# A change to a kernel

A Trainium2 kernel in raw Bass. Each change is traced through the code before it is run; then its result is given, and at the end why.

## The inputs

The reference program's inputs, by name, type and shape:

~~~text
x: float32 [4, 512, 256]
ctx_1024: float32 [4, 512, 256]
g_xattn: float32 [1]
g_ffn: float32 [1]
L0_xattn_Wq: float32 [256, 256]
L0_xattn_bq: float32 [256]
L0_xattn_Wk: float32 [256, 256]
L0_xattn_bk: float32 [256]
L0_xattn_Wv: float32 [256, 256]
L0_xattn_bv: float32 [256]
L0_xattn_Wo: float32 [256, 256]
L0_xattn_bo: float32 [256]
L0_ffn_w_router: float32 [256, 8]
L0_ffn_fc1_w: float32 [8, 256, 512]
L0_ffn_fc2_w: float32 [8, 256, 256]
L0_ffn_gate_w: float32 [256, 512]
L0_ffn_up_w: float32 [256, 512]
L0_ffn_down_w: float32 [512, 256]
~~~

## The kernel

This version passes the check below. Parts that the changes do not touch are left out, as marked.

~~~python
from contextlib import ExitStack
import concourse.bass as bass
from concourse import mybir
P = 128
ALU = mybir.AluOpType
ACT = mybir.ActivationFunctionType
AX = mybir.AxisListType
F32 = mybir.dt.float32
BF16 = mybir.dt.bfloat16
U32 = mybir.dt.uint32
I32 = mybir.dt.int32
def flamingo_layer(nc, x, ctxT, g_xattn, g_ffn, WqT, bq, WkT, bk, WvT, bv, WoT, bo,
                   w_router, fc1_w, fc2_w, gate_w, up_w, down_w, out):
    B, S, D = x.shape
    H = 16
    DK = D // H
    T = B * S
    NT = T // P
    TB = S // P
    DC = D // P
    E = fc1_w.shape[0]
    I2 = fc1_w.shape[2]
    IE = I2 // 2
    ISH = gate_w.shape[1]
    IC = ISH // P
    G = 4
    NG = H // G
    GROUPS = B * NG
    TERMS = 6
    Q_PART = [0, 1, 2, 0, 1, 0]
    K_PART = [0, 0, 0, 1, 1, 2]
    KS = TERMS * DK
    KM = KS + 2
    VW = 2 * DK
    VS = DK + 1
    VROW = (H - 1) * VS + VW
    SLOTS = (2 * T + E * (P - 1)) // P
    UN = 3
    assert SLOTS % UN == 0
    PASSES = SLOTS // UN
    EPS = 1e-5
    q_scr = nc.dram_tensor("q_parts", (B, 3, D, S), BF16, kind="Internal").ap()
    k_scr = nc.dram_tensor("k_parts", (B, 3, D, S), BF16, kind="Internal").ap()
    CAP = T + P
    SPARE = SLOTS - 2 * T // P
    ROWS = E * CAP + SPARE * P
    slot_x = nc.dram_tensor("slot_x", (ROWS, D), F32, kind="Internal").ap()
    slot_y = nc.dram_tensor("slot_y", (SLOTS * P, D), F32, kind="Internal").ap()
    with ExitStack() as stack:
        def sb(name, shape, dt=F32):
            return stack.enter_context(nc.sbuf_tensor(name, shape, dt))
        def sem(name):
            return stack.enter_context(nc.semaphore(name))
        def sems(name, n):
            return [sem(f"{name}{i}") for i in range(n)]
        ident = sb("ident", [P, P])
        before = sb("before", [P, P])
        less = sb("less", [P, 2, P], BF16)
        ones = sb("ones", [P, P])
        W = {n: sb(f"w_{n}", [P, DC, D]) for n in "qkvo"}
# ... lines 61 to 69 left out
        gates = sb("gates", [P, 2])
        tg = sb("tg", [P, 2])
        X = sb("X", [P, NT, D])
        CH = sb("CH", [P, NT, D])
        ZERO = sb("ZERO", [P, D])
        stats = sb("stats", [P, NT, 6])
        mv = sb("mv", [P, NT, 2])
        var_eps = sb("var_eps", [P, NT])
# ... lines 78 to 81 left out
        R3 = sb("R3", [P, 8192])
        R4 = sb("R4", [P, NT * VROW + 1024])
        PS = stack.enter_context(nc.psum_tensor("PS", [P, 8, 512], F32))
        fc1 = R3[:, :].rearrange("p (c e n) -> p c e n", c=DC, e=E)
        XN = R2[:, 0:2048].rearrange("p (s t d) -> p s t d", s=2, t=TB)
        XNT = R2[:, 2048:4096].rearrange("p (s c n) -> p s c n", s=2, c=DC)
        CT = R2[:, 4096:6144].rearrange("p (s c n) -> p s c n", s=2, c=DC)
        QP = R3[:, 5120:8192].bitcast(BF16).rearrange("p (j a n) -> p j a n", j=4, a=3)
        QS = [R1[:, 1024 * g:1024 * (g + 1)].bitcast(BF16).rearrange("p (h n) -> p h n", h=G) for g in range(NG)]
        KST = [R1[:, 4096 + 1024 * g:4096 + 1024 * (g + 1)].bitcast(BF16).rearrange("p (h n) -> p h n", h=G)
               for g in range(NG)]
        PT = R2[:, :].rearrange("p (k h n) -> p k h n", k=TB, h=G)
        VA = R4[:, 0:NT * VROW].rearrange("p (t w) -> p t w", t=NT)
        OT = [R4[:, NT * VROW + 512 * i:NT * VROW + 512 * (i + 1)] for i in range(2)]
# ... lines 96 to 98 left out
        CTT = R2[:, 0:2048].rearrange("p (s c n) -> p s c n", s=2, c=DC)
        AO = R2[:, 2048:4096].rearrange("p (s n) -> p s n", s=4)
        CTT0 = R1[:, 5120:6144].rearrange("p (c n) -> p c n", c=DC)
        AO0 = R1[:, 4096:5120].rearrange("p (s n) -> p s n", s=2)
        H2T = R1[:, 0:4096].rearrange("p (c n) -> p c n", c=DC)
        SG = R2[:, 4096:5120].rearrange("p (s n) -> p s n", s=2)
        HS = R1[:, 4096:8192].rearrange("p (s c n) -> p s c n", s=2, c=IC)
        XG = R4[:, 0:768].rearrange("p (s d) -> p s d", s=UN)
        XGT = R4[:, 768:1536].rearrange("p (s d) -> p s d", s=UN)
        HE = R4[:, 1536:2304].rearrange("p (s d) -> p s d", s=UN)
        HET = R4[:, 2304:3072].rearrange("p (s d) -> p s d", s=UN)
        SE = R2[:, 5120:5888].rearrange("p (s d) -> p s d", s=UN)
        YE = R2[:, 5888:6656].rearrange("p (s d) -> p s d", s=UN)
        NGA = 8
        GA = R3[:, 0:2 * NGA * D].rearrange("p (s k d) -> p s k d", s=NGA, k=2)
        FO = R3[:, 4096:4096 + NGA * D].rearrange("p (s d) -> p s d", s=NGA)
        LG = sb("LG", [P, NT, E])
        mx8 = sb("mx8", [P, NT, 8])
        ix8 = sb("ix8", [P, NT, 8], U32)
        ixf = sb("ixf", [P, NT, 2])
        io8 = sb("io8", [P, E])
        io16 = sb("io16", [P, NT])
        io40 = sb("io40", [P, SLOTS])
        ecap = sb("ecap", [P, E])
        OH = sb("OH", [P, NT, 2, E])
        OHS = sb("OHS", [P, NT, E])
        PRE = sb("PRE", [P, NT + 1, E])
        RK = sb("RK", [P, TB, E])
        PM = sb("PM", [P, NT, 2, E])
        posf = sb("posf", [P, NT, 2])
        pos = sb("pos", [P, NT, 2], U32)
        back = sb("back", [P, NT, 2])
        pos_y = sb("pos_y", [P, NT, 2], U32)
        cnt_gt = sb("cnt_gt", [P, E, NT])
        tl = sb("tl", [P, 4, E])
        shift = sb("shift", [P, 2, E])
        hop = sb("hop", [1, E])
        ge = sb("ge", [1, 2, SLOTS, E])
        eidf = sb("eidf", [1, SLOTS])
        rowf = sb("rowf", [1, SLOTS])
        eid = sb("eid", [1, SLOTS], I32)
        row = sb("row", [1, SLOTS], I32)
        pad = sb("pad", [1, E], I32)
        sc = sb("sc", [P, 4, NT])
        scg = sb("scg", [P, 2, NT])
# ... lines 144 to 165 left out
        h2_ready, h2_t, h2t_ready, lg_done, lg_ready = (sem(n) for n in ("h2_ready", "h2_t", "h2t_ready", "lg_done", "lg_ready"))
        dve_route, chosen, ranked, placed = sem("dve_route"), sem("chosen"), sem("ranked"), sem("placed")
        counted, table_ready, gap_ready, exp_sc = sem("counted"), sem("table_ready"), sem("gap_ready"), sem("exp_sc")
        pos_y_ready = sem("pos_y_ready")
        zero_ready, zero_out, padded, scattered = sem("zero_ready"), sem("zero_out"), sem("padded"), sem("scattered")
        gu_done, silu_ready, hs_ready, down_done, base_ready = (sem(n) for n in ("gu_done", "silu_ready", "hs_ready", "down_done", "base_ready"))
        xg_in = sems("xg_in", UN)
        xg_t, xgt_ready, h1_done, se_ready, he_ready, he1 = (sem(n) for n in ("xg_t", "xgt_ready", "h1_done", "se_ready", "he_ready", "he1"))
        he_t, het_ready, y_done, y_ready = (sem(n) for n in ("he_t", "het_ready", "y_done", "y_ready"))
        y_out = sems("y_out", UN)
        ga_in = sems("ga_in", 2 * NGA)
        fo1, fo_ready = sem("fo1"), sem("fo_ready")
        fo_out = sems("fo_out", NGA)
        block = stack.enter_context(nc.Block())
        def wait(eng, s, n):
            if not isinstance(n, int) or n > 0:
                eng.wait_ge(s, n)
        def over_slots(eng, step):
            for it in range(2):
                for u in range(UN):
                    step(it, u, it == 0, False)
            with eng.Fori(2, PASSES - 1) as it:
                for u in range(UN):
                    step(it, u, False, False)
            for u in range(UN):
                step(PASSES - 1, u, False, True)
        EARLY = 4 * G
        def smax_schedule(i, kt):
            s = 4 * i + 6 + kt
            return s if s < GROUPS * G else None
        OUT_AT = TB + 1
        M2_AT = 2 * TB + 2
        BE = B - 2
        COMBINED = ((0, 1, 2, 2), (2, 2, 2, 0))
        AHEAD = 2
        def qk_bank(b, j):
            return 2 + j if b < B - 1 or j < 2 else j - 2
        def smax_bank(n):
            return 4 + n % 2 if n < EARLY else 3 + n % 3
        def ctt(b, c):
            return CTT[:, b % 2, c, :] if b else CTT0[:, c, :]
        def ctt_bank(b, c):
            return c if b else 4 + c
        def wo_bank(b, h):
            return 2 + h if b else 4 + h
        @block.sync
        def _(sp):
# ... lines 213 to 220 left out
            def store_parts(b):
                for j in range(4):
                    dst = k_scr if j < 2 else q_scr
                    sp.wait_ge(q3_ready, 4 * b + j + 1)
                    sp.dma_start(dst[b, :, (j % 2) * P:(j % 2 + 1) * P, :].rearrange("a p n -> p a n"), QP[:, j, :, :])\
                      .then_inc(qp_out[j], 16)
            def parts_stored(b):
                for j in range(4):
                    sp.wait_ge(qp_out[j], 16 * (b + 1))
# ... lines 230 to 239 left out
            def load_max(i):
                for part, s in ((0, m1_ready), (1, m2_ready)):
                    sp.wait_ge(s, i + 1)
                    sp.dma_start(QS[i % NG][KS + part:KS + part + 1, :, :].rearrange("p h n -> p (h n)"),
                                 mparts[:, i % 2, part, :]).then_inc(m_in[i % 2], 16)
# ... lines 245 to 255 left out
            for i in range(GROUPS):
# ... lines 257 to 270 left out
                        sp.dma_start(fc2[:, c, e, :], fc2_w[e, c * P:(c + 1) * P, :].rearrange("e p n -> p e n"))\
                          .then_inc(w_in["fc2"], 16)
                if i == 2 + E // 2:
                    sp.wait_ge(zero_ready, 1)
                    sp.dma_start(slot_x[E * CAP:ROWS, :].rearrange("(n p) d -> p n d", p=P),
                                 ZERO[:, :].unsqueeze(1).to_broadcast([P, SPARE, D])).then_inc(zero_out, 16)
            pad_row = [sp.alloc_register(f"pad_row_{e}") for e in range(E)]
            load_row = [sp.alloc_register(f"load_row_{u}") for u in range(UN)]
            def rows_at(register, last):
                return bass.ds(sp.snap(register, min_val=0, max_val=last), P)
            sp.wait_ge(table_ready, 3)
            for e in range(E):
                sp.reg_load(pad_row[e], pad[0:1, e:e + 1])
                sp.dma_start(slot_x[rows_at(pad_row[e], E * CAP - P), :], ZERO[:, :]).then_inc(padded, 16)
            for u in range(UN):
                sp.reg_load(load_row[u], row[0:1, u:u + 1])
            sp.wait_ge(zero_out, 16)
            sp.wait_ge(padded, 16 * E)
            sp.wait_ge(scattered, 16 * 2 * NT)
            for u in range(UN):
                sp.dma_start(XG[:, u, :], slot_x[rows_at(load_row[u], ROWS - P), :]).then_inc(xg_in[u], 16)
            def slot_dmas(it, u, first, last):
                j = it * UN + u
                if not last:
                    sp.reg_load(load_row[u], row[0:1, bass.ds(j + UN, 1)])
                    sp.wait_ge(xg_t, j + 1)
                    sp.dma_start(XG[:, u, :], slot_x[rows_at(load_row[u], ROWS - P), :]).then_inc(xg_in[u], 16)
                if not (first and u < 2):
                    store_result(j - 2, (u - 2) % UN)
            def store_result(j, u):
                sp.wait_ge(y_ready, j + 1)
                sp.dma_start(slot_y[bass.ds(j * P, P), :], YE[:, u, :]).then_inc(y_out[u], 16)
            over_slots(sp, slot_dmas)
            for j in (SLOTS - 2, SLOTS - 1):
                store_result(j, j % UN)
            for t in range(NT):
                b, q = divmod(t, TB)
                sp.wait_ge(fo_ready, t + 1)
                sp.dma_start(out[b, q * P:(q + 1) * P, :], FO[:, t % NGA, :]).then_inc(fo_out[t % NGA], 16)
            for n in range(NGA):
                sp.wait_ge(fo_out[n], 16 * (NT // NGA))
        @block.gpsimd
        def _(pool):
            nc.gpsimd.memset(ident[:, :], 0.0).then_inc(const_ready, 1)
            nc.gpsimd.memset(before[:, :], 1.0).then_inc(const_ready, 1)
            nc.gpsimd.memset(ones[:, :], 1.0).then_inc(consts, 1)
            nc.gpsimd.memset(minus_half[:, :], -0.5).then_inc(consts, 1)
            nc.gpsimd.memset(ZERO[:, :], 0.0).then_inc(zero_ready, 1)
            pool.wait_ge(const_ready, 2)
            nc.gpsimd.affine_select(out=ident[:, :], in_=ident[:, :], compare_op=ALU.not_equal, fill=1.0, base=0,
                                    pattern=[[-1, P]], channel_multiplier=1).then_inc(consts, 1)
            nc.gpsimd.affine_select(out=before[:, :], in_=before[:, :], compare_op=ALU.is_gt, fill=0.0, base=0,
                                    pattern=[[1, P]], channel_multiplier=-1).then_inc(consts, 1)
            nc.gpsimd.iota(io8[:, :], [[1, E]], base=0, channel_multiplier=0,
                           allow_small_or_imprecise_dtypes=True).then_inc(consts, 1)
            nc.gpsimd.iota(io16[:, :], [[P, NT]], base=0, channel_multiplier=0,
                           allow_small_or_imprecise_dtypes=True).then_inc(consts, 1)
            nc.gpsimd.iota(io40[:, :], [[1, SLOTS]], base=0, channel_multiplier=0,
                           allow_small_or_imprecise_dtypes=True).then_inc(consts, 1)
            nc.gpsimd.iota(ecap[:, :], [[CAP, E]], base=0, channel_multiplier=0,
                           allow_small_or_imprecise_dtypes=True).then_inc(consts, 1)
            nc.gpsimd.memset(PRE[:, 0, :], 0.0).then_inc(consts, 1)
            nc.gpsimd.memset(VA[:, :, :], 1.0).then_inc(va_ones, 1)
            pool.wait_ge(consts, 3)
            nc.gpsimd.tensor_scalar(less[:, 0, :], ident[:, :], -1.0, None, ALU.mult).then_inc(less_ready, 1)
            nc.gpsimd.tensor_scalar(less[:, 1, :], ident[:, :], -4.0, None, ALU.mult).then_inc(less_ready, 1)
            pool.wait_ge(va_ones, 1)
            for b in range(B):
                pool.wait_ge(ln_ve, b + 1)
                sl = slice(b * TB, (b + 1) * TB)
                nc.gpsimd.tensor_tensor(rstd[:, sl], var_eps[:, sl], minus_half[:, sl], ALU.pow).then_inc(ln_rstd, 1)
            for g in range(NG):
                pool.wait_ge(kones, g) if g else pool.wait_ge(ln_rstd, B)
                nc.gpsimd.memset(KST[g][KS:KM, :, :], 1.0).then_inc(kones, 1)
            pool.wait_ge(kones, NG)
            def rstd_second(b):
                pool.wait_ge(ln_ve, B + b + 1)
                sl = slice(b * TB, (b + 1) * TB)
                nc.gpsimd.tensor_tensor(rstd[:, sl], var_eps[:, sl], minus_half[:, sl], ALU.pow).then_inc(ln_rstd, 1)
            def scatter(b):
                pool.wait_ge(placed, b + 1)
                for t in range(b * TB, (b + 1) * TB):
                    for k in range(2):
                        nc.gpsimd.indirect_dma_start(slot_x, bass.IndirectOffsetOnAxis(ap=pos[:, t, k:k + 1], axis=0),
                                                     CH[:, t, :], None).then_inc(scattered, 16)
            for b in range(B - 1):
                rstd_second(b)
            scatter(0)
            rstd_second(B - 1)
            for b in range(1, B):
                scatter(b)
            pool.wait_ge(pos_y_ready, 1)
            for u in range(UN):
                pool.wait_ge(y_out[u], 16 * (SLOTS // UN))
            for t in range(NT):
                for k in range(2):
                    if t >= NGA:
                        pool.wait_ge(fo_ready, t - NGA + 1)
                    nc.gpsimd.indirect_dma_start(GA[:, t % NGA, k, :], None, slot_y,
                                                 bass.IndirectOffsetOnAxis(ap=pos_y[:, t, k:k + 1], axis=0))\
                        .then_inc(ga_in[2 * (t % NGA) + k], 16)
        @block.scalar
        def _(act):
            act.dma_start(X[:, 0:TB, :], x[0].rearrange("(t p) d -> p t d", p=P)).then_inc(x_in[0], 16)
# ... lines 375 to 383 left out
            def xnt_copy(b):
                if b >= 2:
                    act.wait_ge(qk_done, 4 * (b - 1))
                for c in range(DC):
                    act.wait_ge(xt_done, 2 * b + c + 1)
                    nc.scalar.copy(XNT[:, b % 2, c, :], PS[:, c, :]).then_inc(xnt_ready, 1)
            def bias_of(j):
                return bias_sc[:, 1 - j // 2, j % 2:j % 2 + 1]
            def scale_of(j):
                return 1.0 if j < 2 else 0.25
            def first_part(b, j):
                act.wait_ge(qk_done, 4 * b + j + 1)
                if b:
                    act.wait_ge(qp_out[j], 16 * b)
                nc.scalar.activation(QP[:, j, 0, :], PS[:, qk_bank(b, j), :], ACT.Identity, bias=bias_of(j),
                                     scale=scale_of(j)).then_inc(q1_ready, 1)
            def second_part(b, j):
                act.wait_ge(less1_done, 4 * b + j + 1)
                nc.scalar.activation(QP[:, j, 1, :], PS[:, qk_bank(b, j), :], ACT.Identity, bias=bias_of(j),
                                     scale=scale_of(j)).then_inc(q2_ready, 1)
# ... lines 404 to 419 left out
            def m_first(i):
                act.wait_ge(mt_done, i + 1)
                if i >= 2:
                    act.wait_ge(m_in[i % 2], 32 * (i // 2))
                nc.scalar.copy(mparts[:, i % 2, 0, :], PS[0:G * TB, 7, 0:P]).then_inc(m1_ready, 1)
            def out_copy(i):
                act.wait_ge(pv_done, TB * (i + 1))
                if i >= 2:
                    act.wait_ge(ot_t, i - 1)
                nc.scalar.copy(OT[i % 2], PS[:, 6, :]).then_inc(ot_ready, 1)
# ... lines 430 to 443 left out
            def ctt_first(b):
                act.wait_ge(ct_t, 2 * b + 1)
                if b >= 2:
                    act.wait_ge(wo_done, 2 * (b - 1))
                nc.scalar.copy(CTT[:, b % 2, 0, :], PS[:, 0, :]).then_inc(ctt_ready, 1)
            def h2t_first(b):
                act.wait_ge(h2_t, 2 * b + 1)
                nc.scalar.copy(H2T[:, 0, b * S:(b + 1) * S], PS[:, 4, :]).then_inc(h2t_ready, 1)
            def silu(b, c):
                n = IC * b + c
                act.wait_ge(gu_done, n + 1)
                if n >= 2:
                    act.wait_ge(hs_ready, n - 1)
                nc.scalar.activation(SG[:, n % 2, :], PS[:, 2 * (n % 2), :], ACT.Silu).then_inc(silu_ready, 1)
# ... lines 458 to 475 left out
            def hidden_copy(j, u):
                act.wait_ge(he_t, j + 1)
                nc.scalar.copy(HET[:, u, :], PS[:, 4, 0:IE]).then_inc(het_ready, 1)
# ... lines 479 to 494 left out
        def _(dve):
# ... lines 496 to 504 left out
            def normalise(b, n0, dst, ready):
                dve.wait_ge(ln_rstd, n0 + b + 1)
                for t in range(TB):
                    tt = b * TB + t
                    nc.vector.tensor_scalar(dst(t), X[:, tt, :], mv[:, tt, 0:1], rstd[:, tt:tt + 1],
                                            ALU.subtract, ALU.mult).then_inc(ready, 1)
            def one_max(n):
                s, qt = divmod(n, TB)
                i, j = divmod(s, G)
                dve.wait_ge(smax_done, n + 1)
                if n % 16 == 0 and i >= 2:
                    dve.wait_ge(mt_done, i - 1)
                nc.vector.tensor_reduce(nmax[:, i % 2, j * TB + qt:j * TB + qt + 1], PS[:, smax_bank(n), :], AX.X,
                                        ALU.max, negate=True).then_inc(max_ready, 1)
            early = iter(range(EARLY))
            def early_max(b):
                if b >= 3:
                    n = next(early, None)
                    if n is not None:
                        one_max(n)
            def third_part(b, j):
                dve.wait_ge(less2_done, 4 * b + j + 1)
                nc.vector.tensor_scalar(QP[:, j, 2, :], PS[:, qk_bank(b, j), :], 1.0 if j < 2 else 0.25,
                                        bias_sc[:, 1 - j // 2, j % 2:j % 2 + 1], ALU.mult, ALU.add).then_inc(q3_ready, 1)
# ... lines 529 to 561 left out
            def head_max(s):
                for qt in range(TB):
                    one_max(TB * s + qt)
            def m_second(i):
                dve.wait_ge(m1_ready, i + 1)
                nc.vector.tensor_tensor(mparts[:, i % 2, 1, :], PS[0:G * TB, 7, 0:P], mparts[:, i % 2, 0, :],
                                        ALU.subtract).then_inc(m2_ready, 1)
            def denominators(i):
                dve.wait_ge(ot_t, i + 1)
                if i >= 2:
                    dve.wait_ge(ctx_ready, i - 1)
                o = PS[:, 7, :].rearrange("p (q h w) -> p q h w", q=TB, h=G)
                nc.vector.reciprocal(rden[:, i % 2, :, :], o[:, :, :, DK]).then_inc(rden_ready, 1)
# ... lines 575 to 584 left out
            def ctt_second(b):
                dve.wait_ge(ct_t, 2 * b + 2)
                if b >= 2:
                    dve.wait_ge(wo_done, 2 * (b - 1))
                for c in range(DC) if b == 0 else (1,):
                    nc.vector.tensor_copy(ctt(b, c), PS[:, ctt_bank(b, c), :]).then_inc(ctt_ready, 1)
            def ao(n):
                return AO[:, n % 4, :] if n >= 2 else AO0[:, n, :]
# ... lines 593 to 606 left out
            def statistics(b):
                dve.wait_ge(x1_ready, 2 * b + 2)
                layernorm(b, B)
# ... lines 610 to 633 left out
            def h2t_second(b):
                dve.wait_ge(h2_t, 2 * b + 2)
                nc.vector.tensor_copy(H2T[:, 1, b * S:(b + 1) * S], PS[:, 5, :]).then_inc(h2t_ready, 1)
            def logits(b):
                dve.wait_ge(lg_done, b + 1)
                nc.vector.tensor_copy(LG[:, b * TB:(b + 1) * TB, :],
                                      PS[:, 6, 0:TB * E].rearrange("p (t e) -> p t e", t=TB)).then_inc(lg_ready, 1)
            def hidden(b, c):
                n = IC * b + c
                dve.wait_ge(silu_ready, n + 1)
                if b >= 2:
                    dve.wait_ge(down_done, 2 * (b - 1))
                nc.vector.tensor_tensor(HS[:, b % 2, c, :], SG[:, n % 2, :], PS[:, 2 * (n % 2) + 1, :], ALU.mult)\
                    .then_inc(hs_ready, 1)
            def shared_out(b, h):
                dve.wait_ge(down_done, 2 * b + h + 1)
                tt = slice(b * TB + 2 * h, b * TB + 2 * h + 2)
                nc.vector.scalar_tensor_tensor(out=X[:, tt, :], in0=PS[:, 6 + h, :].rearrange("p (t d) -> p t d", t=2),
                                               scalar=tg[:, 1:2], in1=X[:, tt, :], op0=ALU.mult, op1=ALU.add)\
                    .then_inc(base_ready, 1)
            chain = [0]
            def step(ins):
                chain[0] += 1
                ins.then_inc(dve_route, 1)
                dve.wait_ge(dve_route, chain[0])
            def many(instructions):
                for ins in instructions:
                    chain[0] += 1
                    ins.then_inc(dve_route, 1)
                dve.wait_ge(dve_route, chain[0])
            def choose(b):
                tiles = range(b * TB, (b + 1) * TB)
                sl = slice(b * TB, (b + 1) * TB)
                dve.wait_ge(lg_ready, b + 1)
                many(nc.vector.max(mx8[:, t, :], LG[:, t, :]) for t in tiles)
                many(nc.vector.max_index(ix8[:, t, :], mx8[:, t, :], LG[:, t, :]) for t in tiles)
                step(nc.vector.tensor_copy(ixf[:, sl, :], ix8[:, sl, 0:2]))
                step(nc.vector.tensor_tensor(OH[:, sl, :, :], io8[:, :].unsqueeze(1).unsqueeze(1).to_broadcast([P, TB, 2, E]),
                                             ixf[:, sl, :].unsqueeze(3).to_broadcast([P, TB, 2, E]), ALU.is_equal))
                step(nc.vector.tensor_tensor(OHS[:, sl, :], OH[:, sl, 0, :], OH[:, sl, 1, :], ALU.add))
                for t in tiles:
                    ins = nc.vector.tensor_tensor(PRE[:, t + 1, :], PRE[:, t, :], OHS[:, t, :], ALU.add)
                    if t == tiles[-1]:
                        ins.then_inc(chosen, 1)
                        dve.wait_ge(chosen, b + 1)
                    else:
                        step(ins)
            def place(b):
                sl = slice(b * TB, (b + 1) * TB)
                dve.wait_ge(ranked, b + 1)
                step(nc.vector.tensor_tensor(RK[:, :, :], PS[:, 7, b * TB * E:(b + 1) * TB * E].rearrange("p (t e) -> p t e", t=TB),
                                             ecap[:, :].unsqueeze(1).to_broadcast([P, TB, E]), ALU.add))
                step(nc.vector.tensor_tensor(PM[:, sl, :, :], OH[:, sl, :, :],
                                             RK[:, :, :].unsqueeze(2).to_broadcast([P, TB, 2, E]), ALU.mult))
                step(nc.vector.tensor_reduce(posf[:, sl, :], PM[:, sl, :, :], AX.X, ALU.add))
                nc.vector.tensor_copy(pos[:, sl, :], posf[:, sl, :]).then_inc(placed, 1)
                dve.wait_ge(placed, b + 1)
            def tabulate():
                dve.wait_ge(counted, 1)
                total = PS[:, 7, NT * E:(NT + 1) * E]
                step(nc.vector.tensor_tensor(cnt_gt[:, :, :], total.unsqueeze(2).to_broadcast([P, E, NT]),
                                             io16[:, :].unsqueeze(1).to_broadcast([P, E, NT]), ALU.is_gt))
                nc.vector.tensor_tensor(pad[:, :], PS[0:1, 7, NT * E:(NT + 1) * E], ecap[0:1, :], ALU.add).then_inc(table_ready, 1)
                step(nc.vector.tensor_reduce(tl[:, 0, :], cnt_gt[:, :, :], AX.X, ALU.add))
                src = 0
                for n, d in enumerate((1, 2, 4)):
                    to = n + 1
                    many([nc.vector.tensor_copy(tl[:, to, 0:d], tl[:, src, 0:d]),
                          nc.vector.tensor_tensor(tl[:, to, d:E], tl[:, src, d:E], tl[:, src, 0:E - d], ALU.add)])
                    src = to
                many([nc.vector.tensor_scalar(hop[:, :], tl[0:1, 0, :], -float(P), float(CAP), ALU.mult, ALU.add),
                      nc.vector.tensor_tensor(ge[:, 0, :, :], io40[0:1, :].unsqueeze(2).to_broadcast([1, SLOTS, E]),
                                              tl[0:1, 3, :].unsqueeze(1).to_broadcast([1, SLOTS, E]), ALU.is_ge)])
                many([nc.vector.tensor_tensor(ge[:, 1, :, :], ge[:, 0, :, :],
                                              hop[:, :].unsqueeze(1).to_broadcast([1, SLOTS, E]), ALU.mult),
                      nc.vector.tensor_reduce(eidf[:, :], ge[:, 0, :, :], AX.X, ALU.add)])
                step(nc.vector.tensor_reduce(rowf[:, :], ge[:, 1, :, :], AX.X, ALU.add))
                nc.vector.scalar_tensor_tensor(out=row[:, :], in0=io40[0:1, :], scalar=float(P), in1=rowf[:, :],
                                               op0=ALU.mult, op1=ALU.add).then_inc(table_ready, 1)
                nc.vector.tensor_scalar(eid[:, :], eidf[:, :], float(E - 1), None, ALU.min).then_inc(table_ready, 1)
            def place_results():
                step(nc.vector.tensor_tensor(shift[:, 0, :], tl[:, 3, :], tl[:, 0, :], ALU.subtract))
                step(nc.vector.scalar_tensor_tensor(out=shift[:, 1, :], in0=shift[:, 0, :], scalar=float(P), in1=ecap[:, :],
                                                    op0=ALU.mult, op1=ALU.subtract))
                step(nc.vector.tensor_tensor(PM[:, :, :, :].rearrange("p t k e -> p (t k) e"), OH[:, :, :, :].rearrange("p t k e -> p (t k) e"),
                                             shift[:, 1, :].unsqueeze(1).to_broadcast([P, 2 * NT, E]), ALU.mult))
                step(nc.vector.tensor_reduce(back[:, :, :], PM[:, :, :, :], AX.X, ALU.add))
                nc.vector.tensor_tensor(pos_y[:, :, :], posf[:, :, :], back[:, :, :], ALU.add).then_inc(pos_y_ready, 1)
            dve.wait_ge(consts, 9)
            for b in range(B):
                if b:
# ... lines 725 to 729 left out
                    statistics(b)
                if b:
                    logits(b - 1)
                normalise(b, B, lambda t: CH[:, b * TB + t, :], h2_ready)
                if b:
                    choose(b - 1)
                if b >= 2:
# ... lines 737 to 743 left out
            choose(B - 1)
            nc.vector.tensor_tensor(sc[:, 0, :], mx8[:, :, 1], mx8[:, :, 0], ALU.subtract).then_inc(gap_ready, 1)
            for c in range(AHEAD + 1, IC):
                hidden(0, c)
            place(B - 1)
            tabulate()
            hidden(1, 0)
            place_results()
            for h in range(2):
                shared_out(0, h)
            for b in range(1, BE):
# ... lines 755 to 763 left out
            step(nc.vector.tensor_scalar(scg[:, 1, :], sc[:, 0, :], tg[:, 1:2], None, ALU.mult))
            def slot_result(it, u):
                dve.wait_ge(y_done, it * UN + u + 1)
                wait(dve, y_out[u], it * 16)
                nc.vector.tensor_copy(YE[:, u, :], PS[:, 5 + u, 0:D]).then_inc(y_ready, 1)
            def slot_products(it, u, first, last):
                j = it * UN + u
                dve.wait_ge(se_ready, j + 1)
                wait(dve, he_t, j - UN + 1)
                nc.vector.tensor_tensor(HE[:, u, :], SE[:, u, :], PS[:, 1 + u, IE:I2], ALU.mult).then_inc(he_ready, 1)
                if u == UN - 1:
                    slot_result(it, 0)
                elif not first:
                    slot_result(it - 1, u + 1)
            over_slots(dve, slot_products)
            for u in (1, 2):
                slot_result(PASSES - 1, u)
            def combine(t):
                n = t % NGA
                dve.wait_ge(ga_in[2 * n], 16 * (t // NGA + 1))
                dve.wait_ge(ga_in[2 * n + 1], 16 * (t // NGA + 1))
                dve.wait_ge(base_ready, 2 * (t // TB + 1))
                nc.vector.scalar_tensor_tensor(out=X[:, t, :], in0=GA[:, n, 0, :], scalar=scg[:, 0, t:t + 1],
                                               in1=X[:, t, :], op0=ALU.mult, op1=ALU.add).then_inc(fo1, 1)
                dve.wait_ge(fo1, t + 1)
                if t >= NGA:
                    dve.wait_ge(fo_out[n], 16 * (t // NGA))
                nc.vector.scalar_tensor_tensor(out=FO[:, n, :], in0=GA[:, n, 1, :], scalar=scg[:, 1, t:t + 1],
                                               in1=X[:, t, :], op0=ALU.mult, op1=ALU.add).then_inc(fo_ready, 1)
            done = iter(range(NT))
            for b, tiles_after in zip(range(BE, B), COMBINED):
                for c in range(IC):
                    hidden(b, c)
                    if c == 0 and b > BE:
                        for h in range(2):
                            shared_out(b - 1, h)
                    for _ in range(tiles_after[c]):
                        combine(next(done))
            for h in range(2):
                shared_out(B - 1, h)
            for t in done:
                combine(t)
        @block.tensor
        def _(pe):
            mm = nc.tensor.matmul
# ... lines 809 to 832 left out
            def early_scores(b):
                if b >= 3:
                    n = next(early, None)
                    if n is not None:
                        scores_for_max(n)
            def less_first(b, j):
                pe.wait_ge(q1_ready, 4 * b + j + 1)
                mm(PS[:, qk_bank(b, j), :], less[:, j // 2, :], QP[:, j, 0, :], start=False, stop=True, skip_group_check=True).then_inc(less1_done, 1)
            def less_second(b, j):
                pe.wait_ge(q2_ready, 4 * b + j + 1)
                mm(PS[:, qk_bank(b, j), :], less[:, j // 2, :], QP[:, j, 1, :], start=False, stop=True, skip_group_check=True).then_inc(less2_done, 1)
# ... lines 844 to 887 left out
            def max_transpose(i):
                pe.wait_ge(max_ready, TB * G * (i + 1))
                if i == 0:
                    pe.wait_ge(va_ready, TB * B)
                if i >= 2:
                    pe.wait_ge(ctx_ready, i - 1)
                nc.tensor.transpose(PS[0:G * TB, 7, 0:P], nmax[:, i % 2, :], ident[:, :]).then_inc(mt_done, 1)
# ... lines 895 to 905 left out
            def out_transpose(i):
                pe.wait_ge(ot_ready, i + 1)
                pe.wait_ge(m2_ready, min(i + 2, GROUPS))
                wait(pe, ctx_ready, i)
                for qt in range(TB):
                    last = nc.tensor.transpose(PS[:, 7, qt * P:(qt + 1) * P], OT[i % 2][:, qt * P:(qt + 1) * P], ident[:, :])
                last.then_inc(ot_t, 1)
# ... lines 913 to 945 left out
                def scores(kt, j):
                    n = G * (TB * i + kt) + j
                    if n >= 3:
                        pe.wait_ge(exp_done, n - 2)
                    mm(PS[:, n % 3, :], KST[g][0:KM, j, kt * P:(kt + 1) * P], QS[g][0:KM, j, :],
                       start=True, stop=True).then_inc(st_done, 1)
# ... lines 952 to 1030 left out
            def count():
                pe.wait_ge(placed, B)
                mm(PS[:, 7, NT * E:(NT + 1) * E], ones[:, :], PRE[:, NT, :], start=True, stop=True).then_inc(counted, 1)
# ... lines 1034 to 1069 left out
            def expert_of(register):
                return bass.ds(pe.snap(register, min_val=0, max_val=E - 1), 1)
            def transpose_rows(it, u):
                pe.wait_ge(xg_in[u], (it + 1) * 16)
                wait(pe, xgt_ready, it * UN + u)
                for c in range(DC):
                    last = nc.tensor.transpose(PS[:, 0, c * P:(c + 1) * P], XG[:, u, c * P:(c + 1) * P], ident[:, :])
                last.then_inc(xg_t, 1)
            def transpose_hidden(j, u):
                pe.wait_ge(he_ready, j + 1)
                wait(pe, het_ready, j)
                for c in range(IE // P):
                    last = nc.tensor.transpose(PS[:, 4, c * P:(c + 1) * P], HE[:, u, c * P:(c + 1) * P], ident[:, :])
                last.then_inc(he_t, 1)
# ... lines 1084 to 1129 left out
_INS = ['x', 'ctx_1024T', 'g_xattn', 'g_ffn', 'WqT', 'bq', 'WkT', 'bk', 'WvT', 'bv', 'WoT', 'bo',
        'w_router', 'fc1_w', 'fc2_w', 'gate_w', 'up_w', 'down_w']
def kernel(**inputs):
# ... lines 1133 to 1136 left out
    B, S, D = a['x'].shape
# ... lines 1138 to 1148 left out
    for name, v in zip(_INS, laid):
        v = _np.ascontiguousarray(v)
        arrays[f"in_{name}_dram"] = v
        args.append(nc.dram_tensor(f"in_{name}_dram", v.shape, mybir.dt.from_np(v.dtype), kind="ExternalInput").ap())
    args.append(nc.dram_tensor("out_dram", (B, S, D), F32, kind="ExternalOutput").ap())
# ... lines 1154 to 1157 left out
~~~

## The check

Each version is built for the chip and then run in the instruction-level simulator with its race detector on. The run must end, and the outputs must be finite and agree with the reference within bounds. A version can fail by a data race, a semaphore race, a deadlock, NaN or inf, wrong values, a read of memory that it has not written, or a refusal by the build. The simulator fills memory that was never written with NaN and refuses most reads of bytes that still belong to an earlier tile.

## Change 1, to the kernel above

~~~diff
--- before.py
+++ after.py
@@ -44,8 +44,9 @@
     CAP = T + P
     SPARE = SLOTS - 2 * T // P
     ROWS = E * CAP + SPARE * P
-    slot_x = nc.dram_tensor("slot_x", (ROWS, D), F32, kind="Internal").ap()
-    slot_y = nc.dram_tensor("slot_y", (SLOTS * P, D), F32, kind="Internal").ap()
+    DT = D + 2
+    slot_x = nc.dram_tensor("slot_x", (ROWS, DT), F32, kind="Internal").ap()
+    token_y = nc.dram_tensor("token_y", (2 * T + SLOTS * P, D), F32, kind="Internal").ap()
     with ExitStack() as stack:
         def sb(name, shape, dt=F32):
             return stack.enter_context(nc.sbuf_tensor(name, shape, dt))
@@ -70,8 +71,8 @@
         gates = sb("gates", [P, 2])
         tg = sb("tg", [P, 2])
         X = sb("X", [P, NT, D])
-        CH = sb("CH", [P, NT, D])
-        ZERO = sb("ZERO", [P, D])
+        CH = sb("CH", [P, NT, DT])
+        ZERO = sb("ZERO", [P, DT])
         stats = sb("stats", [P, NT, 6])
         mv = sb("mv", [P, NT, 2])
         var_eps = sb("var_eps", [P, NT])
@@ -103,15 +104,13 @@
         H2T = R1[:, 0:4096].rearrange("p (c n) -> p c n", c=DC)
         SG = R2[:, 4096:5120].rearrange("p (s n) -> p s n", s=2)
         HS = R1[:, 4096:8192].rearrange("p (s c n) -> p s c n", s=2, c=IC)
-        XG = R4[:, 0:768].rearrange("p (s d) -> p s d", s=UN)
+        XG = R4[:, 3072:3072 + UN * DT].rearrange("p (s d) -> p s d", s=UN)
         XGT = R4[:, 768:1536].rearrange("p (s d) -> p s d", s=UN)
         HE = R4[:, 1536:2304].rearrange("p (s d) -> p s d", s=UN)
         HET = R4[:, 2304:3072].rearrange("p (s d) -> p s d", s=UN)
         SE = R2[:, 5120:5888].rearrange("p (s d) -> p s d", s=UN)
         YE = R2[:, 5888:6656].rearrange("p (s d) -> p s d", s=UN)
-        NGA = 8
-        GA = R3[:, 0:2 * NGA * D].rearrange("p (s k d) -> p s k d", s=NGA, k=2)
-        FO = R3[:, 4096:4096 + NGA * D].rearrange("p (s d) -> p s d", s=NGA)
+        GA = R3[:, :].rearrange("p (t k d) -> p t k d", t=NT, k=2)
         LG = sb("LG", [P, NT, E])
         mx8 = sb("mx8", [P, NT, 8])
         ix8 = sb("ix8", [P, NT, 8], U32)
@@ -127,14 +126,14 @@
         PM = sb("PM", [P, NT, 2, E])
         posf = sb("posf", [P, NT, 2])
         pos = sb("pos", [P, NT, 2], U32)
-        back = sb("back", [P, NT, 2])
-        pos_y = sb("pos_y", [P, NT, 2], U32)
+        spill = sb("spill", [P, SLOTS])
+        destf = sb("destf", [P, SLOTS])
+        dest = sb("dest", [P, SLOTS], U32)
         cnt_gt = sb("cnt_gt", [P, E, NT])
         tl = sb("tl", [P, 4, E])
-        shift = sb("shift", [P, 2, E])
         hop = sb("hop", [1, E])
-        ge = sb("ge", [1, 2, SLOTS, E])
-        eidf = sb("eidf", [1, SLOTS])
+        ge = sb("ge", [P, 2, SLOTS, E])
+        eidf = sb("eidf", [P, SLOTS])
         rowf = sb("rowf", [1, SLOTS])
         eid = sb("eid", [1, SLOTS], I32)
         row = sb("row", [1, SLOTS], I32)
@@ -166,16 +165,15 @@
         h2_ready, h2_t, h2t_ready, lg_done, lg_ready = (sem(n) for n in ("h2_ready", "h2_t", "h2t_ready", "lg_done", "lg_ready"))
         dve_route, chosen, ranked, placed = sem("dve_route"), sem("chosen"), sem("ranked"), sem("placed")
         counted, table_ready, gap_ready, exp_sc = sem("counted"), sem("table_ready"), sem("gap_ready"), sem("exp_sc")
-        pos_y_ready = sem("pos_y_ready")
+        tokens_in, token_of, dest_ready, combined = (sem(n) for n in ("tokens_in", "token_of", "dest_ready", "combined"))
         zero_ready, zero_out, padded, scattered = sem("zero_ready"), sem("zero_out"), sem("padded"), sem("scattered")
         gu_done, silu_ready, hs_ready, down_done, base_ready = (sem(n) for n in ("gu_done", "silu_ready", "hs_ready", "down_done", "base_ready"))
         xg_in = sems("xg_in", UN)
         xg_t, xgt_ready, h1_done, se_ready, he_ready, he1 = (sem(n) for n in ("xg_t", "xgt_ready", "h1_done", "se_ready", "he_ready", "he1"))
         he_t, het_ready, y_done, y_ready = (sem(n) for n in ("he_t", "het_ready", "y_done", "y_ready"))
         y_out = sems("y_out", UN)
-        ga_in = sems("ga_in", 2 * NGA)
-        fo1, fo_ready = sem("fo1"), sem("fo_ready")
-        fo_out = sems("fo_out", NGA)
+        ga_in = sems("ga_in", B)
+        tile_ready, out_done = sem("tile_ready"), sem("out_done")
         block = stack.enter_context(nc.Block())
         def wait(eng, s, n):
             if not isinstance(n, int) or n > 0:
@@ -195,8 +193,8 @@
             return s if s < GROUPS * G else None
         OUT_AT = TB + 1
         M2_AT = 2 * TB + 2
-        BE = B - 2
-        COMBINED = ((0, 1, 2, 2), (2, 2, 2, 0))
+        BE = B - 1
+        COMBINED = (0, 2, 3, 0)
         AHEAD = 2
         def qk_bank(b, j):
             return 2 + j if b < B - 1 or j < 2 else j - 2
@@ -271,9 +269,9 @@
                         sp.dma_start(fc2[:, c, e, :], fc2_w[e, c * P:(c + 1) * P, :].rearrange("e p n -> p e n"))\
                           .then_inc(w_in["fc2"], 16)
                 if i == 2 + E // 2:
-                    sp.wait_ge(zero_ready, 1)
+                    sp.wait_ge(zero_ready, 3)
                     sp.dma_start(slot_x[E * CAP:ROWS, :].rearrange("(n p) d -> p n d", p=P),
-                                 ZERO[:, :].unsqueeze(1).to_broadcast([P, SPARE, D])).then_inc(zero_out, 16)
+                                 ZERO[:, :].unsqueeze(1).to_broadcast([P, SPARE, DT])).then_inc(zero_out, 16)
             pad_row = [sp.alloc_register(f"pad_row_{e}") for e in range(E)]
             load_row = [sp.alloc_register(f"load_row_{u}") for u in range(UN)]
             def rows_at(register, last):
@@ -294,28 +292,37 @@
                 if not last:
                     sp.reg_load(load_row[u], row[0:1, bass.ds(j + UN, 1)])
                     sp.wait_ge(xg_t, j + 1)
+                    sp.wait_ge(dest_ready, j + 1)
                     sp.dma_start(XG[:, u, :], slot_x[rows_at(load_row[u], ROWS - P), :]).then_inc(xg_in[u], 16)
-                if not (first and u < 2):
-                    store_result(j - 2, (u - 2) % UN)
-            def store_result(j, u):
-                sp.wait_ge(y_ready, j + 1)
-                sp.dma_start(slot_y[bass.ds(j * P, P), :], YE[:, u, :]).then_inc(y_out[u], 16)
             over_slots(sp, slot_dmas)
-            for j in (SLOTS - 2, SLOTS - 1):
-                store_result(j, j % UN)
-            for t in range(NT):
-                b, q = divmod(t, TB)
-                sp.wait_ge(fo_ready, t + 1)
-                sp.dma_start(out[b, q * P:(q + 1) * P, :], FO[:, t % NGA, :]).then_inc(fo_out[t % NGA], 16)
-            for n in range(NGA):
-                sp.wait_ge(fo_out[n], 16 * (NT // NGA))
+            for u in range(UN):
+                sp.wait_ge(y_out[u], 16 * (SLOTS // UN))
+            for b in range(B):
+                sp.dma_start(GA[:, b * TB:(b + 1) * TB, :, :].rearrange("p t k d -> p t (k d)"),
+                             token_y[2 * b * S:2 * (b + 1) * S, :].rearrange("(t p k) d -> p t (k d)", p=P, k=2))\
+                  .then_inc(ga_in[b], 16)
+            for n in range(NT // 2):
+                b, h = divmod(n, 2)
+                if b < BE:
+                    sp.wait_ge(tile_ready, 2 * n + 2)
+                else:
+                    sp.wait_ge(base_ready, n + 1)
+                sp.dma_start(out[b, 2 * h * P:2 * (h + 1) * P, :].rearrange("(t p) d -> p t d", p=P),
+                             X[:, 2 * n:2 * n + 2, :]).then_inc(out_done, 16)
+            sp.wait_ge(out_done, 16 * (NT // 2))
         @block.gpsimd
         def _(pool):
             nc.gpsimd.memset(ident[:, :], 0.0).then_inc(const_ready, 1)
             nc.gpsimd.memset(before[:, :], 1.0).then_inc(const_ready, 1)
             nc.gpsimd.memset(ones[:, :], 1.0).then_inc(consts, 1)
             nc.gpsimd.memset(minus_half[:, :], -0.5).then_inc(consts, 1)
-            nc.gpsimd.memset(ZERO[:, :], 0.0).then_inc(zero_ready, 1)
+            nc.gpsimd.memset(ZERO[:, 0:D], 0.0).then_inc(zero_ready, 1)
+            nc.gpsimd.memset(ZERO[:, D:D + 1], 16.0 * T).then_inc(zero_ready, 1)
+            nc.gpsimd.memset(ZERO[:, D + 1:DT], -1.0).then_inc(zero_ready, 1)
+            nc.gpsimd.iota(spill[:, :], [[P, SLOTS]], base=2 * T, channel_multiplier=1,
+                           allow_small_or_imprecise_dtypes=True).then_inc(tokens_in, 1)
+            nc.gpsimd.iota(CH[:, :, D], [[2 * P, NT]], base=0, channel_multiplier=2,
+                           allow_small_or_imprecise_dtypes=True).then_inc(tokens_in, 1)
             pool.wait_ge(const_ready, 2)
             nc.gpsimd.affine_select(out=ident[:, :], in_=ident[:, :], compare_op=ALU.not_equal, fill=1.0, base=0,
                                     pattern=[[-1, P]], channel_multiplier=1).then_inc(consts, 1)
@@ -348,6 +355,7 @@
                 sl = slice(b * TB, (b + 1) * TB)
                 nc.gpsimd.tensor_tensor(rstd[:, sl], var_eps[:, sl], minus_half[:, sl], ALU.pow).then_inc(ln_rstd, 1)
             def scatter(b):
+                pool.wait_ge(tokens_in, 2)
                 pool.wait_ge(placed, b + 1)
                 for t in range(b * TB, (b + 1) * TB):
                     for k in range(2):
@@ -359,16 +367,11 @@
             rstd_second(B - 1)
             for b in range(1, B):
                 scatter(b)
-            pool.wait_ge(pos_y_ready, 1)
-            for u in range(UN):
-                pool.wait_ge(y_out[u], 16 * (SLOTS // UN))
-            for t in range(NT):
-                for k in range(2):
-                    if t >= NGA:
-                        pool.wait_ge(fo_ready, t - NGA + 1)
-                    nc.gpsimd.indirect_dma_start(GA[:, t % NGA, k, :], None, slot_y,
-                                                 bass.IndirectOffsetOnAxis(ap=pos_y[:, t, k:k + 1], axis=0))\
-                        .then_inc(ga_in[2 * (t % NGA) + k], 16)
+            for j in range(SLOTS):
+                pool.wait_ge(dest_ready, j + 1)
+                pool.wait_ge(y_ready, j + 1)
+                nc.gpsimd.indirect_dma_start(token_y, bass.IndirectOffsetOnAxis(ap=dest[:, j:j + 1], axis=0),
+                                             YE[:, j % UN, :], None).then_inc(y_out[j % UN], 16)
         @block.scalar
         def _(act):
             act.dma_start(X[:, 0:TB, :], x[0].rearrange("(t p) d -> p t d", p=P)).then_inc(x_in[0], 16)
@@ -668,6 +671,7 @@
                 many(nc.vector.max(mx8[:, t, :], LG[:, t, :]) for t in tiles)
                 many(nc.vector.max_index(ix8[:, t, :], mx8[:, t, :], LG[:, t, :]) for t in tiles)
                 step(nc.vector.tensor_copy(ixf[:, sl, :], ix8[:, sl, 0:2]))
+                step(nc.vector.tensor_copy(CH[:, sl, D + 1], ixf[:, sl, 0]))
                 step(nc.vector.tensor_tensor(OH[:, sl, :, :], io8[:, :].unsqueeze(1).unsqueeze(1).to_broadcast([P, TB, 2, E]),
                                              ixf[:, sl, :].unsqueeze(3).to_broadcast([P, TB, 2, E]), ALU.is_equal))
                 step(nc.vector.tensor_tensor(OHS[:, sl, :], OH[:, sl, 0, :], OH[:, sl, 1, :], ALU.add))
@@ -702,23 +706,15 @@
                           nc.vector.tensor_tensor(tl[:, to, d:E], tl[:, src, d:E], tl[:, src, 0:E - d], ALU.add)])
                     src = to
                 many([nc.vector.tensor_scalar(hop[:, :], tl[0:1, 0, :], -float(P), float(CAP), ALU.mult, ALU.add),
-                      nc.vector.tensor_tensor(ge[:, 0, :, :], io40[0:1, :].unsqueeze(2).to_broadcast([1, SLOTS, E]),
-                                              tl[0:1, 3, :].unsqueeze(1).to_broadcast([1, SLOTS, E]), ALU.is_ge)])
-                many([nc.vector.tensor_tensor(ge[:, 1, :, :], ge[:, 0, :, :],
+                      nc.vector.tensor_tensor(ge[:, 0, :, :], io40[:, :].unsqueeze(2).to_broadcast([P, SLOTS, E]),
+                                              tl[:, 3, :].unsqueeze(1).to_broadcast([P, SLOTS, E]), ALU.is_ge)])
+                many([nc.vector.tensor_tensor(ge[0:1, 1, :, :], ge[0:1, 0, :, :],
                                               hop[:, :].unsqueeze(1).to_broadcast([1, SLOTS, E]), ALU.mult),
                       nc.vector.tensor_reduce(eidf[:, :], ge[:, 0, :, :], AX.X, ALU.add)])
-                step(nc.vector.tensor_reduce(rowf[:, :], ge[:, 1, :, :], AX.X, ALU.add))
+                step(nc.vector.tensor_reduce(rowf[:, :], ge[0:1, 1, :, :], AX.X, ALU.add))
                 nc.vector.scalar_tensor_tensor(out=row[:, :], in0=io40[0:1, :], scalar=float(P), in1=rowf[:, :],
                                                op0=ALU.mult, op1=ALU.add).then_inc(table_ready, 1)
-                nc.vector.tensor_scalar(eid[:, :], eidf[:, :], float(E - 1), None, ALU.min).then_inc(table_ready, 1)
-            def place_results():
-                step(nc.vector.tensor_tensor(shift[:, 0, :], tl[:, 3, :], tl[:, 0, :], ALU.subtract))
-                step(nc.vector.scalar_tensor_tensor(out=shift[:, 1, :], in0=shift[:, 0, :], scalar=float(P), in1=ecap[:, :],
-                                                    op0=ALU.mult, op1=ALU.subtract))
-                step(nc.vector.tensor_tensor(PM[:, :, :, :].rearrange("p t k e -> p (t k) e"), OH[:, :, :, :].rearrange("p t k e -> p (t k) e"),
-                                             shift[:, 1, :].unsqueeze(1).to_broadcast([P, 2 * NT, E]), ALU.mult))
-                step(nc.vector.tensor_reduce(back[:, :, :], PM[:, :, :, :], AX.X, ALU.add))
-                nc.vector.tensor_tensor(pos_y[:, :, :], posf[:, :, :], back[:, :, :], ALU.add).then_inc(pos_y_ready, 1)
+                nc.vector.tensor_scalar(eid[:, :], eidf[0:1, :], float(E - 1), None, ALU.min).then_inc(table_ready, 1)
             dve.wait_ge(consts, 9)
             for b in range(B):
                 if b:
@@ -730,7 +726,7 @@
                     statistics(b)
                 if b:
                     logits(b - 1)
-                normalise(b, B, lambda t: CH[:, b * TB + t, :], h2_ready)
+                normalise(b, B, lambda t: CH[:, b * TB + t, 0:D], h2_ready)
                 if b:
                     choose(b - 1)
                 if b >= 2:
@@ -748,7 +744,6 @@
             place(B - 1)
             tabulate()
             hidden(1, 0)
-            place_results()
             for h in range(2):
                 shared_out(0, h)
             for b in range(1, BE):
@@ -766,43 +761,46 @@
                 dve.wait_ge(y_done, it * UN + u + 1)
                 wait(dve, y_out[u], it * 16)
                 nc.vector.tensor_copy(YE[:, u, :], PS[:, 5 + u, 0:D]).then_inc(y_ready, 1)
-            def slot_products(it, u, first, last):
-                j = it * UN + u
+            def destination(j):
+                u = j % UN
+                dve.wait_ge(xg_in[u], 16 * (j // UN + 1))
+                nc.vector.scalar_tensor_tensor(out=destf[:, j:j + 1], in0=XG[:, u, D + 1:DT], scalar=eidf[:, j:j + 1],
+                                               in1=XG[:, u, D:D + 1], op0=ALU.not_equal, op1=ALU.add).then_inc(token_of, 1)
+                dve.wait_ge(token_of, j + 1)
+                nc.vector.tensor_tensor(dest[:, j:j + 1], destf[:, j:j + 1], spill[:, j:j + 1], ALU.min).then_inc(dest_ready, 1)
+            dve.wait_ge(tokens_in, 2)
+            destination(0)
+            for j in range(SLOTS):
+                it, u = divmod(j, UN)
                 dve.wait_ge(se_ready, j + 1)
                 wait(dve, he_t, j - UN + 1)
                 nc.vector.tensor_tensor(HE[:, u, :], SE[:, u, :], PS[:, 1 + u, IE:I2], ALU.mult).then_inc(he_ready, 1)
+                if j + 1 < SLOTS:
+                    destination(j + 1)
                 if u == UN - 1:
                     slot_result(it, 0)
-                elif not first:
+                elif it:
                     slot_result(it - 1, u + 1)
-            over_slots(dve, slot_products)
             for u in (1, 2):
                 slot_result(PASSES - 1, u)
             def combine(t):
-                n = t % NGA
-                dve.wait_ge(ga_in[2 * n], 16 * (t // NGA + 1))
-                dve.wait_ge(ga_in[2 * n + 1], 16 * (t // NGA + 1))
-                dve.wait_ge(base_ready, 2 * (t // TB + 1))
-                nc.vector.scalar_tensor_tensor(out=X[:, t, :], in0=GA[:, n, 0, :], scalar=scg[:, 0, t:t + 1],
-                                               in1=X[:, t, :], op0=ALU.mult, op1=ALU.add).then_inc(fo1, 1)
-                dve.wait_ge(fo1, t + 1)
-                if t >= NGA:
-                    dve.wait_ge(fo_out[n], 16 * (t // NGA))
-                nc.vector.scalar_tensor_tensor(out=FO[:, n, :], in0=GA[:, n, 1, :], scalar=scg[:, 1, t:t + 1],
-                                               in1=X[:, t, :], op0=ALU.mult, op1=ALU.add).then_inc(fo_ready, 1)
-            done = iter(range(NT))
-            for b, tiles_after in zip(range(BE, B), COMBINED):
-                for c in range(IC):
-                    hidden(b, c)
-                    if c == 0 and b > BE:
-                        for h in range(2):
-                            shared_out(b - 1, h)
-                    for _ in range(tiles_after[c]):
-                        combine(next(done))
+                dve.wait_ge(ga_in[t // TB], 16)
+                nc.vector.scalar_tensor_tensor(out=X[:, t, :], in0=GA[:, t, 0, :], scalar=scg[:, 0, t:t + 1],
+                                               in1=X[:, t, :], op0=ALU.mult, op1=ALU.add).then_inc(combined, 1)
+                dve.wait_ge(combined, t + 1)
+                nc.vector.scalar_tensor_tensor(out=X[:, t, :], in0=GA[:, t, 1, :], scalar=scg[:, 1, t:t + 1],
+                                               in1=X[:, t, :], op0=ALU.mult, op1=ALU.add).then_inc(tile_ready, 1)
+            tiles = iter(range(NT))
+            def combine_next(count):
+                for _ in range(count):
+                    combine(next(tiles))
+            for c in range(IC):
+                hidden(BE, c)
+                combine_next(COMBINED[c])
+            combine_next(NT - sum(COMBINED))
+            dve.wait_ge(tile_ready, NT)
             for h in range(2):
-                shared_out(B - 1, h)
-            for t in done:
-                combine(t)
+                shared_out(BE, h)
         @block.tensor
         def _(pe):
             mm = nc.tensor.matmul
~~~

### Trace

1. Hunks in order.
   - DRAM: `slot_x` rows widen to `DT = D + 2`; `slot_y` becomes `token_y` with `2 * T + SLOTS * P` rows.
   - SBUF: `CH` and `ZERO` widen. `XG` moves to R4 from 3072. `GA` takes all of R3, and `FO` goes.
   - Small tiles: `spill`, `destf`, `dest` are added; `back`, `pos_y`, `shift` go; `ge` and `eidf` get P partitions.
   - Semaphores: `tokens_in`, `token_of`, `dest_ready`, `combined`, `tile_ready`, `out_done` are added; `ga_in` has B members.
   - `BE` becomes `B - 1`, and `COMBINED` is flat.
   - Sync: `dest_ready` wait added, result stores removed, four GA loads, eight output stores from `X`.
   - Pool: three ZERO memsets, two iotas, a scatter per slot in place of the gathers.
   - Vector: expert column in `choose`, wider table, `place_results` removed, static slot loop with `destination`, `combine` in place.

2. Sizes. `GA` fills 8192 columns as `t=NT, k=2, d=D`; with H = 16 and the 0.25 query scale, DK = 16, D = 256, NT = 16. `io40` suggests SLOTS near 40: with TB = 4, B = 4, T = 2048, E = 8, (4096 + 1016) // 128 = 39, PASSES = 13, SPARE = 7. CAP = 2176. DT = 258.

3. Space and aliases. VROW = 15*17 + 32 = 287, so R4 has 16*287 + 1024 = 5616 columns. XG covers 3072 to 3846, while HET ends at 3072, so the expert buffers do not overlap. The first XG load comes after `table_ready`, `padded` and all `scattered`, long after attention's `VA`, which the old XG also overlaid. Lines 96 to 98 are left out. Net SBUF growth is about 300 bytes, since `ge` on one partition already reserved its bytes everywhere; the total cannot be formed.

4. Does every row carry its tag before it is scattered? Column D comes from `iota(CH[:, :, D], [[2 * P, NT]], ... channel_multiplier=2)`: 256t + 2p, twice the token number. Column D+1 comes from `step(nc.vector.tensor_copy(CH[:, sl, D + 1], ixf[:, sl, 0]))`, the first-choice expert. `normalise` writes only 0:D. `scatter(b)` waits `tokens_in` 2 and `placed` b+1, and `placed` follows that waited step. All 258 columns are written in time.

5. Padding rows. ZERO gets 0, 16T = 32768 and -1 by three memsets, and Sync waits `zero_ready` 3 before its first use; the `padded` stores follow on the same queue. A slot may hold up to 127 rows past an expert's count, and 128 pad rows cover them. Spare slots read the region from E*CAP, guarded by `zero_out`. So no unwritten DRAM row is loaded.

6. Is the destination right? `destf` = (D+1 column != eidf[j]) + D column. A first-choice row gives 2*token, a second-choice row 2*token + 1. A pad row gives 32769, and `min` with `spill` = 4096 + 128j + p selects the spill row. The last is 4096 + 4991 = 9087 in 9088 rows. Real rows are at most 4095, below every spill value. All are exact in fp32, below the 2^24 limit the Trainium skill gives for VectorE. An expert holds a token once, so indices within one scatter are unique, as the skill's DMA page demands.

7. Is `eidf` valid on all partitions? `total` comes from a `ones` matmul, so it is equal on all 128, and `tl` and `io40` are full height. `ge[:, 0]` is written full height and waited by `many`; `ge[0:1, 1]` is used only by `rowf` on partition 0. For spare slots eidf = 8, and -1 != 8 still yields spill. `eid` reads row 0 clamped to 7.

8. Slot handshake. `destination(0)` waits `xg_in[0]` 16, then DVE does HE(0), then `destination(1)`. Sync at j = 0 loads slot 3 after `xg_t` 1 and `dest_ready` 1, so both readers of XG[0] are done. Middle, j = 20: `destination(20)` waits `xg_in[2]` 112; the load of 23 waits `dest_ready` 21. Last: `destination(38)` waits 208 on `xg_in[2]`, loaded on Sync's trip 35; trips 36 to 38 load nothing. Each `xg_in` has one load in flight.

9. Can this deadlock? `destination(j + 1)` needs load j+1, which needs `dest_ready` j-1, already given two trips earlier. The tensor queue's slot order in 1084 to 1129 is left out; asking for row j+3 before the first product of j needs only `dest_ready` j+1, issued after HE(j-1). A cycle would take a deeper lookahead than XG's three buffers allow without four transposes ahead; nothing printed shows that.

10. YE and `token_y`. DVE writes YE[u] after `y_out[u]` it*16, Pool scatters after `y_ready` j+1 and `dest_ready` j+1. `dest` has one column per slot, never rewritten. Pass 12 waits 192; the finish is 208 = 16*13. Different scatters touch different rows, so in-flight DMAs, which the skill says are unordered, do not collide.

11. GA. Sync waits all three `y_out` totals before the loads. Every slot's first product has then been read, so fc1 in R3 is dead. Row (t*128 + p)*2 + k matches 256t + 2p + k, and all 4096 rows were written, two per token. Each batch has its own `ga_in`, awaited at 16.

12. The removed `dve.wait_ge(base_ready, 2 * (t // TB + 1))`. Does `combine` read X from `shared_out` without a completion wait? The skill warns that DVE issue order does not make a read-after-write safe. For b = 0 to 2 `shared_out` precedes `step(nc.vector.tensor_scalar(scg[:, 1, :] ...` on the queue, and that step's semaphore is awaited; the skill calls VectorE's queue strict FIFO. Moreover 39 slots of waited work follow before any GA arrives. That closes the hazard for these batches. The placement of `shared_out(2)` sits in 755 to 763, left out; old `shared_out(1)` was nowhere else printed, so that loop must issue it for its b.

13. Batch 3. `combine(12..15)` adds into X before `shared_out(3)`; addition commutes. Between the two ops of one tile is `dve.wait_ge(combined, t + 1)`, and before `shared_out(BE)` is `tile_ready, NT`. 0 + 2 + 3 + 0 plus 11 gives 16 combines.

14. Output stores. n = 0 waits `tile_ready` 2, n = 5 waits 12. n = 6 and 7 wait `base_ready` 7 and 8: six increments come from batches 0 to 2, then one per half. No later write touches a stored tile. `out_done` is only awaited at the full 128.

15. `BE` = 3 shifts gate/up/down of batch 2 ahead of the slots in every engine that loops on `BE`. `hidden(2, c)` waits `down_done` 2 for HS. The tensor and scalar loops are left out, so bank reuse around slots cannot be checked here. New operands: scalar is `[P, 1]` fp32, all inputs of `destination` are SBUF at partition 0, and Pool touches no PSUM. Legal.

16. Weighing. No fault followed. The riskiest access is `combine` reading X without its old wait, closed by the awaited `scg` step; next is XG's second reader, closed by `sp.wait_ge(dest_ready, j + 1)`. Forecast: it passes, with residual doubt in the left-out `BE` loops.

Verdict before the run: it passes the check (chance of passing: 80 in 100).

### Result

The version passed the check. It also gave the right result on a Trainium2 chip.

## Why change 1 passed

A near version failed with a data race:

~~~text
RaceCondition: Single-core race (core 0)
WRITE(token_y) without proper synchronization with prior op WRITE(token_y) that updates y_out1 to 192, but this WRITE only waited on y_out1 >= 176. Both are SDMA packets (numbered per (queue, engine) ring, over the whole run, in the order their producers registered them): prior is packets on SWDGE queue 0 (qPoolDynamic) engines 4,5,6,7,8,9,10,11,12,13,14,15 (#66 on engine 0); current is packets on SWDGE queue 0 (qPoolDynamic) engines 0,1,2,3,4,5,6,7,8,9,10,11,12,13,14,15 (#67 on engine 0): the two DMAs spray these bytes over their engines differently (or the simulator does not know which engin [cut]
[cut]
~~~

From that version to this one:

~~~diff
--- before.py
+++ after.py
@@ -318,5 +318,5 @@
             nc.gpsimd.memset(minus_half[:, :], -0.5).then_inc(consts, 1)
             nc.gpsimd.memset(ZERO[:, 0:D], 0.0).then_inc(zero_ready, 1)
-            nc.gpsimd.memset(ZERO[:, D:D + 1], 4.0 * T).then_inc(zero_ready, 1)
+            nc.gpsimd.memset(ZERO[:, D:D + 1], 16.0 * T).then_inc(zero_ready, 1)
             nc.gpsimd.memset(ZERO[:, D + 1:DT], -1.0).then_inc(zero_ready, 1)
             nc.gpsimd.iota(spill[:, :], [[P, SLOTS]], base=2 * T, channel_multiplier=1,
~~~

The easiest place to break is the pad rows' destination. `destination` computes `destf` as the tag column plus one (a pad row's -1 never equals `eidf`), then takes `ALU.min` with `spill`. Pad rows are sure to stay apart only if the tag plus one is at least the largest spill value.

The views imply T = 2048 and SLOTS = 39, so `spill` is 4096 + 128j + p, at most 9087. `memset(ZERO[:, D:D + 1], 16.0 * T)` gives 32769 after the addition, so the minimum is always the spill row, different for every slot and partition.

With `4.0 * T` the pad value is 8193. From slot 32, partition 2 (8194), the minimum is 8193, so pad rows of later slots share one row. The message shows two unordered writes of `token_y`. `y_out1` reaches 192 at its twelfth scatter, slot 34; the later write is likely slot 35, whose `y_ready` carries only the vector engine's wait for 176 on `y_out[1]`. Nothing orders a slot's scatter against those of the two slots before it, and only distinct rows make that safe. The rule comes from the message and the DMA page: sharing a queue does not order two DMAs' writes to the same bytes. Row 8193 is never loaded into `GA`, so by the code the clash would not alter the output; no chip run of the near version is shown.

The trace in hindsight. Steps 6 and 10 decided it: 32769 against a last spill row of 9087, and "Different scatters touch different rows". Step 16 ranked `combine` as riskiest instead, while the near version broke on the pad tag.

Step 9 is false in "already given two trips earlier": `dest_ready` reaches j-1 in `destination(j-2)`, issued in trip j-3, three trips before trip j. The conclusion stands.

Step 9's tensor lookahead, step 12's `shared_out(2)` and step 15's `BE` loops rested on left-out lines. The pass shows no deadlock or race there in this run, and the chip run gave the right result.

To carry over. When padding rows are scattered through a minimum of a sentinel and a per-slot spill row, check that the sentinel exceeds the largest spill row, because unordered scatters are safe only on distinct rows.
